# A change to a kernel

A Trainium2 kernel in Tile. Each change is traced through the code before it is run; then its result is given, and at the end why.

## The inputs

From the reference program:

~~~python
kernel_name = 'mk_conv_seq_d1_conv_nchw512_3e84c6'
def setup_inputs(seed: int = 0):
    np.random.seed(seed)
    _w = jnp.asarray
    def _rec_inputs():
        import jax
        import jax.numpy as jnp
        _gk = jax.random.key(seed)
        x = -0.0001732 + 1 * jax.random.normal(jax.random.fold_in(_gk, 1), (4, 512, 48, 48), jnp.float32)
        return x
    x = _rec_inputs()
    def _L0_conv_setup():
        import math
        import jax, jax.numpy as jnp
        import numpy as np
        EPS = 1e-05
        NUM_GROUPS = 32
        def _group_norm(x, scale, bias):
            b, c, h, w = x.shape
            xr = x.reshape(b, NUM_GROUPS, c // NUM_GROUPS, h, w)
            mean = xr.mean(axis=(2, 3, 4), keepdims=True)
            var = xr.var(axis=(2, 3, 4), keepdims=True)
            xn = ((xr - mean) * jax.lax.rsqrt(var + EPS)).reshape(b, c, h, w)
            return xn * scale[None, :, None, None] + bias[None, :, None, None]
        key = jax.random.key(seed)
        ks = jax.random.split(key, 4)
        B, C, H, W = (4, 512, 48, 48)
        return {'x': jax.random.normal(ks[0], (B, C, H, W), dtype=jnp.float32), 'gn_scale': jnp.ones((C,), dtype=jnp.float32), 'gn_bias': jnp.zeros((C,), dtype=jnp.float32), 'qkv_w': jax.random.normal(ks[1], (3 * C, C), dtype=jnp.float32) * (1.0 / math.sqrt(C)), 'qkv_b': jnp.zeros((3 * C,), dtype=jnp.float32), 'proj_w': jax.random.normal(ks[2], (C, C), dtype=jnp.float32) * (1.0 / math.sqrt(C)), 'proj_b': jnp.zeros((C,), dtype=jnp.float32), 'num_heads': 8}
    _L0_conv_all = _L0_conv_setup()
    _L0_conv_in = {k: v for k, v in _L0_conv_all.items() if k in ('gn_scale', 'gn_bias', 'qkv_w', 'qkv_b', 'proj_w', 'proj_b', )}
    del _L0_conv_all
    return {
        "x": x,
        "L0_conv_gn_scale": _L0_conv_in["gn_scale"],
        "L0_conv_gn_bias": _L0_conv_in["gn_bias"],
        "L0_conv_qkv_w": _L0_conv_in["qkv_w"],
        "L0_conv_qkv_b": _L0_conv_in["qkv_b"],
        "L0_conv_proj_w": _L0_conv_in["proj_w"],
        "L0_conv_proj_b": _L0_conv_in["proj_b"],
    }
~~~

## The kernel

This version passes the check below. Parts that the changes do not touch are left out, as marked.

~~~python
import math
from collections import deque
from contextlib import ExitStack
import numpy as np
import concourse.bass as bass
import concourse.tile as tile
from concourse import mybir
from concourse._compat import with_exitstack
from concourse.masks import make_identity
F32 = mybir.dt.float32
F32R = mybir.dt.float32r
F16 = mybir.dt.float16
# ... lines 13 to 15 left out
AX = mybir.AxisListType
PSUM = bass.MemoryType.PSUM
DRAM = bass.MemoryType.DRAM
B, C, T = 4, 512, 48 * 48
HEADS, D = 8, 64
GROUP = C // 32
EPS = 1e-5
P = 128
NC = C // P
NPAIR = HEADS // 2
NG = B * NPAIR
NT = T // P
SCALE = float(np.float16(1.0 / math.sqrt(math.sqrt(D))))
BURST = 3
BEHIND = 2
LAG = 2
GTB = 384
GNB = T // GTB
GTPB = GTB // P
QB = 512
QBLOCKS = [(o, min(QB, T - o)) for o in range(0, T, QB)]
NQ = len(QBLOCKS)
SUM_MIN, SUM_MAX = 256.0, 60000.0
# ... lines 39 to 50 left out
):
    nc = tc.nc
    const = ctx.enter_context(tc.tile_pool(name="const", bufs=1))
    xpool = ctx.enter_context(tc.tile_pool(name="xpool", bufs=2))
    blkp = ctx.enter_context(tc.tile_pool(name="blkp", bufs=2))
    apool = ctx.enter_context(tc.tile_pool(name="apool", bufs=5))
    ppool = ctx.enter_context(tc.tile_pool(name="ppool", bufs=4))
    work = ctx.enter_context(tc.tile_pool(name="work", bufs=2))
    ps_s = ctx.enter_context(tc.tile_pool(name="ps_s", bufs=2, space=PSUM))
    ps_av = ctx.enter_context(tc.tile_pool(name="ps_av", bufs=1, space=PSUM))
    ps_m = ctx.enter_context(tc.tile_pool(name="ps_m", bufs=2, space=PSUM))
    ps_w = ctx.enter_context(tc.tile_pool(name="ps_w", bufs=1, space=PSUM))
    def load_x(b):
        chunks = []
# ... lines 65 to 75 left out
    bproj = const.tile([P, NC], F32, name="bproj")
# ... lines 77 to 82 left out
    for part in (1, 0, 2):
# ... lines 84 to 120 left out
    sums = []
# ... lines 122 to 135 left out
            pm = ps_w.tile([P, NC], F32, tag="pw", name=f"gmean_{b}")
# ... lines 137 to 145 left out
            pv = ps_w.tile([P, NC], F32, tag="pw", name=f"gvar_{b}")
# ... lines 147 to 162 left out
    def pair_items(g):
        b, pr = divmod(g, NPAIR)
        ke, ko, qe, qo, vv = kq[g % 2]
        hn, pw = {}, {}
# ... lines 167 to 182 left out
                pw[name] = ps_w.tile([P, GTB], F32, tag="pw", name=f"{name}_{g}")
# ... lines 184 to 198 left out
        def put_qk(part, j, even, odd):
            def done(ps):
                col = part * NPAIR + pr
                for lo, t in ((0, even), (D, odd)):
                    nc.scalar.activation(
                        t[lo : lo + D, bass.ts(j, GTB)],
                        ps[lo : lo + D, :],
                        AF.Identity,
                        bias=bqk[lo : lo + D, col : col + 1],
                        scale=SCALE,
                    )
            return done
# ... lines 211 to 215 left out
                pt = ps_w.tile([P, GTPB, 2, D], F16, tag="pw", name=f"vtr_{g}_{j}")
# ... lines 217 to 243 left out
            pt = ps_w.tile([P, GTB], F32, tag="pw", name=f"mt_{g}_{j}")
# ... lines 245 to 257 left out
        for j in range(GNB):
# ... lines 259 to 265 left out
            for i in range(GTPB):
                for s in range(GNB):
                    items.append(
                        (0.35, lambda j=j, i=i, s=s, mx=mx: max_tile(j, i, s, mx[0]))
                    )
            items.append((0.3, lambda j=j, mx=mx: put_max(j, mx[0])))
            items.append(("block", j))
        return items
    atts = {}
    def proj_items(b, j):
        cols = bass.ts(j, GTB)
        at, pw = {}, {}
        def load():
            at[0] = blkp.tile([P, NC, GTB], F32, tag="blk", name=f"a32_{b}_{j}")
            for c in range(NC):
                nc.gpsimd.tensor_copy(at[0][:, c, :], atts[b * NPAIR + c][:, cols])
        def one(o, c):
            if c == 0:
                pw[o] = ps_w.tile([P, GTB], F32, tag="pw", name=f"pr_{b}_{j}_{o}")
            nc.tensor.matmul(
                pw[o],
                wproj[:, c, bass.ts(o, P)],
# ... lines 288 to 291 left out
            if c == NC - 1:
                xt = xs[b][o][:, cols]
                nc.vector.scalar_tensor_tensor(
                    xt, pw[o], bproj[:, o : o + 1], xt, ALU.add, ALU.add
                )
                nc.sync.dma_start(out[b, bass.ts(o, P), cols], xt)
        items = [(0.0, load)]
        for o in range(NC):
            for c in range(NC):
                items.append((0.64, lambda o=o, c=c: one(o, c)))
        return items
    def attend(g, items):
        ke, ko, qe, qo, vv = kq[g % 2]
        heads = ((ke, qe, D + 2), (ko, qo, P))
        att = apool.tile([P, T], F16, tag="att", name=f"att_{g}")
        atts[g] = att
        steps = [(j, h, s) for j in range(GNB) for h in range(2) for s in range(NT // 2)]
        total = sum(w for w, _ in items) or 1.0
        done, nxt = 0.0, 0
        pt, av, avs = {}, {}, {}
        def scores(k):
            j, h, s = steps[k]
            kk, qq, rows = heads[h]
            ps = ps_s.tile([P, 2, 512], F32, tag="ps", name=f"ps_{g}_{k}")
            for i in range(2):
                nc.tensor.matmul(
                    ps[:, i, :GTB],
                    kk[0:rows, bass.ts(2 * s + i, P)],
                    qq[0:rows, bass.ts(j, GTB)],
# ... lines 321 to 324 left out
            nc.scalar.activation(pt[k], ps[:, :, :GTB], AF.Exp)
        def values(k):
            j, h, s = steps[k]
            if s == 0:
                av[0] = ps_av.tile([D + 1, GTB], F32, tag="av", name=f"av_{g}_{j}_{h}")
            for i in range(2):
                nc.tensor.matmul(
                    av[0],
                    vv[:, 2 * s + i, h, :],
                    pt[k][:, i, :],
                    start=(s == 0 and i == 0),
                    stop=(s == NT // 2 - 1 and i == 1),
                )
            del pt[k]
            if s < NT // 2 - 1:
                return
            if h == 0:
                avs[j] = work.tile([P, GTB], F32, tag="avs", bufs=3, name=f"avs_{g}_{j}")
            sm = sums[(j // 2) % 2]
            r = 32 * (2 * (j % 2) + h)
            nc.vector.tensor_copy(avs[j][h * D : (h + 1) * D, :], av[0][0:D, :])
            nc.scalar.copy(sm[r : r + 1, :], av[0][D : D + 1, :])
            if h == 0 or j % 2 == 0:
                return
            inv = work.tile([P, GTB], F32, tag="inv", name=f"inv_{g}_{j}")
            nc.vector.reciprocal(inv[0:97, :], sm[0:97, :])
            for jj in (j - 1, j):
                r = 64 * (jj % 2)
                ib = work.tile([P, GTB], F32, tag="ib", name=f"ib_{g}_{jj}")
                nc.gpsimd.partition_broadcast(ib, inv[r + 32 : r + 33, :], P)
                nc.gpsimd.partition_broadcast(ib[0:D, :], inv[r : r + 1, :], D)
                nc.gpsimd.tensor_tensor(
                    att[:, bass.ts(jj, GTB)], avs[jj], ib, ALU.mult
                )
        n = len(steps)
        for k in range(n + LAG):
# ... lines 361 to 363 left out
            while nxt < len(items) and done <= share:
                w, run = items[nxt]
                run()
                done += w
                nxt += 1
            if k >= LAG:
                values(k - LAG)
        while nxt < len(items):
            items[nxt][1]()
            nxt += 1
    def merged(items, at_block):
        found = []
        for it in items:
            if it[0] == "block":
                found += at_block(it[1])
            else:
                found.append(it)
        return found
    nothing = lambda j: []
    for _, run in norm_items(0) + merged(pair_items(0), nothing):
        run()
    last = B * NPAIR - 1
    for g in range(last + 1):
        b, pr = divmod(g, NPAIR)
        items = []
        if pr == 1 and b + 1 < B:
            xs[b + 1] = load_x(b + 1)
        if pr == 2 and b + 1 < B:
            items += norm_items(b + 1)
        if g < last:
# ... lines 394 to 398 left out
    for j in range(GNB):
        for _, run in proj_items(B - 1, j):
            run()
@with_exitstack
def fast_path(
    ctx: ExitStack,
    tc: tile.TileContext,
    flag,
# ... lines 407 to 414 left out
):
    nc = tc.nc
    const = ctx.enter_context(tc.tile_pool(name="const", bufs=1))
    xpool = ctx.enter_context(tc.tile_pool(name="xpool", bufs=1))
    qkp = ctx.enter_context(tc.tile_pool(name="qkp", bufs=3))
    vpool = ctx.enter_context(tc.tile_pool(name="vpool", bufs=1))
    apool = ctx.enter_context(tc.tile_pool(name="apool", bufs=8))
    ppool = ctx.enter_context(tc.tile_pool(name="ppool", bufs=3))
    work = ctx.enter_context(tc.tile_pool(name="work", bufs=2))
    small = ctx.enter_context(tc.tile_pool(name="small", bufs=2))
    dram = ctx.enter_context(tc.tile_pool(name="dram", bufs=4, space=DRAM))
    ps_s = ctx.enter_context(tc.tile_pool(name="ps_s", bufs=3, space=PSUM))
    ps_av = ctx.enter_context(tc.tile_pool(name="ps_av", bufs=1, space=PSUM))
    ps_w = ctx.enter_context(tc.tile_pool(name="ps_w", bufs=1, space=PSUM))
    hn = {}
    def load_x(b, j, c, engine):
        o, n = QBLOCKS[j]
        t = xpool.tile([P, n], F32, tag=f"x{c}_{j}", name=f"x_{b}_{c}_{j}")
        engine.dma_start(t, x[b, bass.ts(c, P), o : o + n])
# ... lines 434 to 437 left out
    gsc = const.tile([P, NC], F32, name="gsc")
    gbi = const.tile([P, NC], F32, name="gbi")
    bqkv = const.tile([P, 3 * NC], F32, name="bqkv")
    bproj = const.tile([P, NC], F32, name="bproj")
    wqkv = const.tile([P, NC, 3 * C], F32, name="wqkv")
# ... lines 443 to 445 left out
    nc.gpsimd.dma_start(bproj, proj_b)
    def load_w(part, cols, engine):
        cols = slice(part * C + cols.start, part * C + cols.stop)
        engine.dma_start(
# ... lines 450 to 452 left out
    for c in range(NC):
        for j in range(NQ):
# ... lines 455 to 460 left out
    bv = const.tile([P, C], F32, name="bv")
    brow = dram.tile([1, C], F32, tag="brow", bufs=1, name="brow")
# ... lines 463 to 467 left out
    whi = const.tile([P, NC, C], F32R, name="whi")
    wlo = const.tile([P, NC, C], F32R, name="wlo")
    wproj = {}
    def load_wproj(c):
        wproj[c] = work.tile([P, C], F32, tag="res", bufs=3, name=f"wproj_{c}")
        nc.sync.dma_start(wproj[c], proj_wT[bass.ts(c, P), :])
    def split_wproj(c):
        w = wproj.pop(c)
        nc.vector.tensor_copy(whi[:, c, :], w)
        nc.vector.tensor_tensor(
            wlo[:, c, :], w, whi[:, c, :].bitcast(F32), ALU.subtract
        )
    gmat = const.tile([P, P // GROUP, GROUP], F32, name="gmat")
    nc.gpsimd.memset(gmat, 1.0 / GROUP)
    for sign, base in ((1, 0), (-1, GROUP - 1)):
        nc.gpsimd.affine_select(
            out=gmat,
            in_=gmat,
            compare_op=ALU.is_ge,
            fill=0.0,
            base=base,
            pattern=[[-sign * GROUP, P // GROUP], [0, GROUP]],
            channel_multiplier=sign,
        )
    gmat2 = gmat.rearrange("p g j -> p (g j)")
    mhalf = const.tile([P, NC], F32, name="mhalf")
    nc.gpsimd.memset(mhalf, -0.5)
    ones = const.tile([P, 1], F32, name="ones")
# ... lines 496 to 502 stand in the diff
        if alone[0]:
            return ps_s.tile([P, 2, QB], F32, tag="ps", name=name)[:, 0, :]
        return ps_w.tile([P, QB], F32, tag="pw", name=name)
    stat, coef = {}, {}
    ALL = range(NC)
    def stats(b, j, c):
        if b not in stat:
            stat[b] = (
                small.tile([P, NC, NQ, 6], F32, tag="st", bufs=1, name=f"st_{b}"),
                small.tile([P, NC, 2], F32, tag="mv", name=f"mv_{b}"),
            )
        nc.vector.bn_stats(stat[b][0][:, c, j, :], hn[b, c, j])
    def aggregate(b, chunks=ALL):
        st, mv = stat[b]
        for c in chunks:
            nc.vector.bn_aggr(mv[:, c, :], st[:, c].rearrange("p j s -> p (j s)"))
    def columns(b, chunks, *names):
        for n in names:
            if (n, b) not in coef:
                coef[n, b] = small.tile([P, NC], F32, tag=n, name=f"{n}_{b}")
        return [coef[n, b][:, chunks[0] : chunks[-1] + 1] for n in names]
    def group_mean(b, bank, chunks=ALL):
        mv = stat[b][1][:, chunks[0] : chunks[-1] + 1]
        pm = bank[:, : len(chunks)]
# ... lines 527 to 530 left out
        nc.vector.tensor_tensor(dev2, dev, dev, ALU.mult)
        nc.vector.tensor_tensor(var, mv[:, :, 1], dev2, ALU.add)
    def group_rstd(b, bank, chunks=ALL):
        pv = bank[:, : len(chunks)]
        veps, rstd, var = columns(b, chunks, "veps", "rstd", "gvar")
        nc.tensor.matmul(pv, gmat2, var, start=True, stop=True)
        nc.vector.tensor_scalar(veps, pv, EPS, None, ALU.add)
        nc.gpsimd.tensor_tensor(rstd, veps, mhalf[:, : len(chunks)], ALU.pow)
    def coefficients(b, chunks=ALL):
# ... lines 540 to 543 left out
        nc.vector.tensor_tensor(ga, rstd, gsc[:, cs], ALU.mult)
        nc.vector.tensor_tensor(mga, mean, ga, ALU.mult)
        nc.vector.tensor_tensor(gb, gbi[:, cs], mga, ALU.subtract)
    def norm(b, j, c):
        t = hn[b, c, j]
        ga, gb = columns(b, (c,), "ga", "gb")
        nc.vector.tensor_scalar(t, t, ga, gb, ALU.mult, ALU.add)
    def norm_chunk(b, c):
        ga, gb = columns(b, (c,), "ga", "gb")
        for j in range(NQ):
            t = hn[b, c, j]
            nc.scalar.activation(t, t, AF.Identity, bias=gb, scale=ga)
    def piece(us, run, first=False, last=False, when=None):
        return [us, run, first, last, when, 0, NG]
    def chain_pieces(us, one, steps):
        def run(chunks):
            for c in chunks:
                one(c)
        return [
            piece(us * len(chunks), lambda chunks=chunks: run(chunks), i == 0, last)
            for i, chunks in enumerate(steps)
            for last in (i == len(steps) - 1,)
# ... lines 566 to 569 left out
    def qk_steps(g, part, j, bank=None):
        b, pr = divmod(g, NPAIR)
        o, n = QBLOCKS[j]
        pw = {0: bank}
        def one(c):
# ... lines 575 to 578 left out
            if c == 0 and bank is None:
                pw[0] = chain_bank(f"pqk_{g}_{part}_{j}")
            w0 = part * C + pr * P
            for lo in (0, D):
                nc.tensor.matmul(
                    pw[0][lo : lo + D, :n],
                    wqkv[:, c, w0 + lo : w0 + lo + D],
# ... lines 586 to 589 left out
            if c == NC - 1:
                col = part * NPAIR + pr
                nc.vector.tensor_scalar(
                    qk[g][part][:, o : o + n],
# ... lines 594 to 596 left out
                    ALU.add,
                    ALU.mult,
                )
        return one
    def qk_chain(g, part, j):
        n = QBLOCKS[j][1]
        steps = qk_steps(g, part, j)
        return chain_pieces(n / 600.0, steps, HALVES if n == QB else WHOLE)
    vv = {}
    def v_chain(b, half, i):
        cols = bass.ts(half, C // 2)
        pw = {}
        def one(a):
            if a == 0:
# ... lines 611 to 614 left out
                pw[0] = chain_bank(f"pv_{b}_{half}_{i}").rearrange(
                    "p (a n) -> p a n", a=2
                )
            at = (i + a) * P % QB
            for c in range(NC):
                for lo in (0, D):
                    nc.tensor.matmul(
                        pw[0][lo : lo + D, a, :],
                        hn[b, c, i * P // QB][:, at + lo : at + lo + D],
                        wqkv[:, c, 2 * C + half * C // 2 :][:, : C // 2],
                        start=(c == 0),
                        stop=(c == NC - 1),
                    )
            if a == 1:
                nc.vector.tensor_tensor(
                    vv[b, half][:, i : i + 2, :],
                    pw[0],
                    bv[:, cols].unsqueeze(1).to_broadcast((P, 2, C // 2)),
                    ALU.add,
                )
        return chain_pieces(1.72, one, (range(1), range(1, 2)))
    now = [0]
    tasks, loads = deque(), deque()
    normed, turn = {}, {}
    atts, res, at32 = {}, {}, {}
    proj_list = [
        (j, range(m, m + QB // n))
        for j, (_, n) in enumerate(QBLOCKS)
        for m in range(0, NC, QB // n)
    ]
    def rows_of(dram_tensor, b, j, chunks):
        o, n = QBLOCKS[j]
        found = dram_tensor[b, chunks[0] * P : (chunks[-1] + 1) * P, o : o + n]
# ... lines 648 to 655 stand in the diff
                [P, QB], F32, tag="res", bufs=3, name=f"r_{b}_{j}_{chunks[0]}"
            )
# ... lines 658 to 726 stand in the diff
        for j, (o, n) in enumerate(QBLOCKS):
            count = NT * n // QB // BURST
            stream += [(g, j, k, k == count - 1) for k in range(count)]
    per_pair = len(stream) // NG
    per_batch = per_pair * NPAIR
    def scores(u):
        g, j, k, _ = u
        o, n = QBLOCKS[j]
        per = QB // n
        qt, kt = qk[g]
        pt = ppool.tile([P, BURST, 2, QB], F16, tag="p", name=f"p_{g}_{j}_{k}")
        for r in range(BURST):
            ps = ps_s.tile([P, 2, QB], F32, tag="ps", name=f"ps_{g}_{j}_{k}_{r}")
            for a in range(per):
                i = (k * BURST + r) * per + a
                for h in range(2):
                    rows = slice(h * D, (h + 1) * D)
                    nc.tensor.matmul(
                        ps[:, h, a * n : (a + 1) * n],
                        kt[rows, bass.ts(i, P)],
                        qt[rows, o : o + n],
                        start=True,
                        stop=True,
                    )
            nc.scalar.activation(pt[:, r], ps, AF.Exp)
        pts[u] = pt
    def values(u):
        g, j, k, last = u
        b, pr = divmod(g, NPAIR)
        o, n = QBLOCKS[j]
        per = QB // n
        pt = pts.pop(u)
        if k == 0:
            if j == 0:
                atts[g] = apool.tile([P, T], F16, tag="att", name=f"att_{g}")
            av[0] = ps_av.tile([P, QB], F32, tag="av", name=f"av_{g}_{j}")
        for r in range(BURST):
            for a in range(per):
                i = (k * BURST + r) * per + a
                for h in range(2):
                    lo = h * D
                    nc.tensor.matmul(
                        av[0][lo : lo + D, :n],
                        vv[b, pr // 2][:, i, pr % 2 * P + lo : pr % 2 * P + lo + D],
                        pt[:, r, h, a * n : (a + 1) * n],
# ... lines 772 to 789 stand in the diff
        if k == 1:
            acc[g, j] = [
                work.tile(
                    [P, BURST, 2, QB], F16, tag="acc", bufs=1, name=f"acc_{g}_{j}"
                )
            ]
        t = acc[g, j][0]
        nc.vector.tensor_tensor(t, before, pt, ALU.add)
        if last:
# ... lines 799 to 808 stand in the diff
            for r in range(t.shape[1])
            for a in range(per)
        ]
        for i, (t, r, a) in enumerate(steps):
            for h in range(2):
                lo = h * D
                nc.tensor.matmul(
                    sl[lo : lo + D, :n],
                    ones16,
                    t[:, r, h, a * n : (a + 1) * n],
# ... lines 819 to 848 stand in the diff
            nc.gpsimd.tensor_scalar(t, sm, limit, None, op)
            nc.gpsimd.tensor_tensor(ok, ok, t, ALU.mult)
    def invert(g, j):
        n = QBLOCKS[j][1]
        per = n // P
        inv = small.tile([P, 2, QB // P], F32, tag="inv", name=f"inv_{g}_{j}")
        nc.vector.reciprocal(inv[:, :, :per], sums[g, j][:, :, :per])
        row = dram.tile([2, QB], F32, tag="row", name=f"row_{g}_{j}")
        nc.sync.dma_start(
            row[:, :n].rearrange("h (p i) -> p h i", i=per), inv[:, :, :per]
        )
        rowd[g, j] = row
    def spread(g, j):
        n = QBLOCKS[j][1]
        row = rowd.pop((g, j))
        ib = work.tile([P, QB], F32, tag="rows", name=f"ib_{g}_{j}")
        for h in range(2):
            nc.sync.dma_start(
                ib[h * D : (h + 1) * D, :n], row[h : h + 1, :n].to_broadcast((D, n))
            )
        ibs[g, j] = ib
    def divide(g, j):
        o, n = QBLOCKS[j]
        nc.gpsimd.tensor_tensor(
            atts[g][:, o : o + n],
            avx.pop((g, j))[:, :n],
            ibs.pop((g, j))[:, :n],
            ALU.mult,
        )
    beside = []
    def put(pieces, after=0, need=NG):
# ... lines 880 to 887 stand in the diff
            for c in range(NC):
                tasks.append((now[0] + 3, lambda c=c: stats(b, j, c)))
            if j == NQ - 1:
                tasks.append((now[0] + 3, lambda: step(aggregate, b)))
        loads.append((now[0] + 1, run))
    def step(run, b, *args):
        run(b, *args)
        turn[run, b] = now[0]
    def follows(run, b):
        return lambda: turn.get((run, b), now[0]) < now[0]
    def norm_bank(b):
        return ps_s.tile([P, 2, QB], F32, tag="ps", name=f"norm_{b}")[:, 0, :]
    def group_scale(b):
        group_rstd(b, norm_bank(b))
        tasks.append((now[0] + 1, lambda: coefficients(b)))
        for j in range(NQ):
            for c in range(NC):
                def run(j=j, c=c):
                    norm(b, j, c)
                    normed[b, j, c] = now[0]
                tasks.append((now[0] + 1, run))
    def do_tasks(room):
        n = now[0]
        while loads and loads[0][0] <= n:
            loads.popleft()[1]()
        while tasks and tasks[0][0] <= n and room > 0:
# ... lines 914 to 921 stand in the diff
            pieces = v_chain(b, half, i)
            last = (b, i * P // QB, NC - 1)
            if half == 0:
                pieces[0][4] = lambda last=last: normed.get(last, now[0]) < now[0]
            put(pieces, (g - 2) * per_pair + 1, g)
    ends = [i for i, u in enumerate(stream) if u[3]]
    projs = {(b, j): proj_pieces(b, j) for b in range(B) for j in range(NQ)}
# ... lines 929 to 935 stand in the diff
    def put_proj(b, j, *which):
# ... lines 937 to 942 stand in the diff
        if b == 0:
            for j in range(NQ):
                if j < NC:
                    put_run(load_wproj, j)
                if j > 0:
                    put_run(split_wproj, j - 1)
                put_qk(g + 1, 1, (j,))
                put_qk(g + 1, 0, (j,))
        put_qk(g + 2, 1)
        put_qk(g + 2, 0)
# ... lines 953 to 974 stand in the diff
                put_convert(old, 0)
            put_qk(g + 3, 1, (j,))
            put_qk(g + 3, 0, (j,))
            put_run(reload, b + 1, j)
        norms = [
            (
                lambda b=b: step(group_mean, b + 1, norm_bank(b + 1)),
                follows(aggregate, b + 1),
            ),
            (lambda b=b: group_scale(b + 1), follows(group_mean, b + 1)),
        ]
        if b > 0:
            for j in range(3):
                put_proj(old, j)
                put_convert(old, j + 1)
            put_proj(old, 3, 0)
            put_run(norms[0][0], when=norms[0][1])
            put_proj(old, 3, 1)
            put_run(norms[1][0], when=norms[1][1])
            put_proj(old, 3, 2, 3)
            put_convert(old, 4)
        else:
            for run, when in norms:
                put_run(run, when=when)
        put_v(b + 1, 0)
        if b > 0:
            put_proj(old, 4)
        put_qk(g + 4, 1)
        put_qk(g + 4, 0)
        put_qk(g + 5, 1)
        put_qk(g + 5, 0)
    six = [(1, j) for j in range(NQ)] + [(0, 0)]
    banks = [
        ps_s.tile([P, 2, QB], F32, tag="ps", name=f"ps_{i}") for i in range(3)
    ]
    chains = [qk_steps(0, *a, banks[i // 2][:, i % 2, :]) for i, a in enumerate(six)]
    def all_stats(c):
        for j in range(NQ):
            stats(0, j, c)
        aggregate(0, (c,))
    def small_bank(name):
        return ps_w.tile([P, QB], F32, tag="pw", name=name)
    all_stats(0)
    group_mean(0, small_bank("mean_0"), (0,))
    group_rstd(0, small_bank("var_0"), (0,))
    all_stats(1)
    for c in range(NC):
# ... lines 1022 to 1025 left out
        for i, chain in enumerate(chains):
            chain(c)
            if c + 1 < NC and i == 0:
                group_mean(0, small_bank(f"mean_0_{c + 1}"), (c + 1,))
            if c + 1 < NC and i == 2:
                group_rstd(0, small_bank(f"var_0_{c + 1}"), (c + 1,))
    for j in range(1, NQ):
        for p in qk_chain(0, 0, j):
# ... lines 1034 to 1037 left out
    alone[0] = False
    credit = [0.0]
    def issue():
        us, run = beside.pop(0)[:2]
        run()
        credit[0] -= us
    def fill(n):
        now[0] = n
        idle = beside and beside[0][4] and not beside[0][4]()
        do_tasks(
            (2 if idle else 0)
            if ended(n - 1)
            else (2 if idle else 1) if ended(n - BEHIND - 1) else 4 if idle else 2
        )
        rate, work = 0.0, 0.0
        for us, _, _, _, _, _, need in beside:
            work += us
            left = min(need * per_pair, len(stream)) - n
            rate = max(rate, work / max(left, 1))
        credit[0] = min(credit[0] + rate, 4.0)
        closed = False
        while beside:
            us, _, first, last, when, after, _ = beside[0]
            if after > n or (first and closed) or (when and not when()):
                break
            if credit[0] < us / 2:
                break
            issue()
            closed = closed or last
    def wanted(g):
        while any(p[6] <= g for p in beside):
            while loads:
                loads.popleft()[1]()
            while tasks:
                tasks.popleft()[1]()
            issue()
# ... lines 1074 to 1083 stand in the diff
            add(stream[n - 1])
        if summed:
# ... lines 1086 to 1096 stand in the diff
        if ended(n - BEHIND - 4) and stream[n - BEHIND - 4][:2] in ibs:
# ... lines 1098 to 1122 stand in the diff
    keep = ctx.enter_context(tc.tile_pool(name="keep", bufs=1))
    flag = keep.tile([1, 1], I32, name="flag")
    kinds = mybir.EngineType
    engines = {kinds.PE, kinds.DVE, kinds.Pool, kinds.SP, kinds.Activation}
    with tc.manual_schedule(engines=engines):
        fast_path(tc, flag, *args)
    fails = nc.values_load(
        flag[0:1, 0:1],
        min_val=0,
        max_val=1,
        skip_runtime_bounds_check_because="it is the result of a comparison",
    )
    with tc.If(fails > 0):
        general_path(tc, *args)
def kernel(
    x,
    L0_conv_gn_scale,
    L0_conv_gn_bias,
    L0_conv_qkv_w,
    L0_conv_qkv_b,
    L0_conv_proj_w,
    L0_conv_proj_b,
):
# ... lines 1146 to 1149 left out
    arrays = {
        "x_dram": np.ascontiguousarray(np.asarray(x).reshape(B, C, T)),
# ... lines 1152 to 1159 left out
    args = [
        nc.dram_tensor(n, a.shape, mybir.dt.from_np(a.dtype), kind="ExternalInput").ap()
        for n, a in arrays.items()
    ]
    out = nc.dram_tensor("out_dram", (B, C, T), F32, kind="ExternalOutput").ap()
    with tile.TileContext(nc) as tc:
        group_norm_attention(tc, *args, out)
    r = run_bass_kernel_spmd(nc, [arrays], core_ids=[0])
    return r.results[0]["out_dram"].reshape(B, C, 48, 48)
~~~

## The check

Each version is built for the chip and then run in the instruction-level simulator with its race detector on. The run must end, and the outputs must be finite and agree with the reference within bounds. A version can fail by a data race, a semaphore race, a deadlock, NaN or inf, wrong values, a read of memory that it has not written, or a refusal by the build. The simulator fills memory that was never written with NaN and refuses most reads of bytes that still belong to an earlier tile. Tile gives a tile its slot at its first write; tiles of one tag take their slots in the order in which the code first writes them, while other ready work may be reordered; a deadlock over slots is found when the kernel is built.

## Change 1, to the kernel above

~~~diff
--- before.py
+++ after.py
@@ -496,7 +496,7 @@
     nc.gpsimd.memset(ones, 1.0)
     ones16 = const.tile([P, D], F16, name="ones16")
     nc.gpsimd.memset(ones16, 1.0)
-    fine = const.tile([P, 2, QB // P], F32, name="fine")
+    fine = const.tile([P, 2 * QB // P], F32, name="fine")
     nc.gpsimd.memset(fine, 1.0)
     alone = [True]
     def chain_bank(name):
@@ -648,8 +648,8 @@
         return found.rearrange("(m p) n -> p m n", p=P)
     def residual(b, j, chunks):
         n = QBLOCKS[j][1]
-        if at_end(b, j):
-            tag = f"x{chunks[0]}_{j - NQ + 2}"
+        if in_two(b, j):
+            tag = f"x{chunks[0]}_{(j - NQ + 2) % 3}"
             xt = xpool.tile([P, QB], F32, tag=tag, name=f"r_{b}_{j}_{chunks[0]}")
         else:
             xt = work.tile(
@@ -658,69 +658,80 @@
         xt = xt.rearrange("p (m n) -> p m n", n=n)
         nc.sync.dma_start(xt, rows_of(x, b, j, chunks))
         res[b, j, chunks[0]] = xt
-    def at_end(b, j):
+    def in_two(b, j):
+        return b == B - 1 and j >= NQ - 3
+    def left_over(b, j):
         return b == B - 1 and j >= NQ - 2
-    def att32(b, j, pairs=range(NC)):
+    def att32(b, j, pairs=range(NC), engine=None):
         o, n = QBLOCKS[j]
-        if (b, j) not in at32:
-            if at_end(b, j):
-                at32[b, j] = [
-                    xpool.tile([P, n], F32R, tag=f"x{c}_{j}", name=f"a32_{b}_{j}_{c}")
-                    for c in range(NC)
-                ]
+        for c in pairs:
+            if left_over(b, j):
+                t = xpool.tile([P, n], F32R, tag=f"x{c}_{j}", name=f"a32_{b}_{j}_{c}")
             else:
                 t = work.tile(
-                    [P, NC, QB], F32R, tag="a32", bufs=1, name=f"a32_{b}_{j}"
+                    [P, QB], F32R, tag=f"a32_{c}", bufs=1, name=f"a32_{b}_{j}_{c}"
                 )
-                at32[b, j] = [t[:, c, :n] for c in range(NC)]
-        for c in pairs:
-            engine = nc.vector if direct(b * NPAIR + c, j) else nc.gpsimd
-            engine.tensor_copy(at32[b, j][c], atts[b * NPAIR + c][:, o : o + n])
-    def proj_chain(b, j, m, ps):
+            at32[b, j, c] = t[:, :n]
+            (engine or nc.gpsimd.tensor_copy)(
+                at32[b, j, c], atts[b * NPAIR + c][:, o : o + n]
+            )
+    def proj_chain(b, j, m, ps, pairs=range(NC)):
         n = QBLOCKS[j][1]
-        for c in range(NC):
-            for i, w in enumerate((whi, wlo)):
-                nc.tensor.matmul(
-                    ps[:, :n],
-                    w[:, c, bass.ts(m, P)],
-                    at32[b, j][c],
-                    start=(c == 0 and i == 0),
-                    stop=(c == NC - 1 and i == 1),
-                )
+        steps = [(c, w) for c in pairs for w in (whi, wlo)]
+        for i, (c, w) in enumerate(steps):
+            nc.tensor.matmul(
+                ps[:, :n],
+                w[:, c, bass.ts(m, P)],
+                at32[b, j, c],
+                start=(i == 0),
+                stop=(i == len(steps) - 1),
+            )
+    FIRST, LAST = range(NC - 1), range(NC - 1, NC)
+    def proj_run(b, j, chunks, pairs=range(NC), bank=None):
+        n = QBLOCKS[j][1]
+        if bank is None:
+            bank = chain_bank(f"pr_{b}_{j}_{chunks[0]}")
+        places = [bank[:, i * n : (i + 1) * n] for i in range(len(chunks))]
+        for m, ps in zip(chunks, places):
+            proj_chain(b, j, m, ps, pairs)
+        xt = res[b, j, chunks[0]]
+        def evacuate():
+            if pairs == LAST:
+                ps = bank[:, : len(chunks) * n].rearrange("p (m n) -> p m n", n=n)
+                nc.vector.tensor_tensor(xt, ps, xt, ALU.add)
+            else:
+                for i, m in enumerate(chunks):
+                    bias = bproj[:, m : m + 1]
+                    nc.vector.scalar_tensor_tensor(
+                        xt[:, i], places[i], bias, xt[:, i], ALU.add, ALU.add
+                    )
+        def store(engine=nc.sync):
+            engine.dma_start(rows_of(out, b, j, chunks), xt)
+        return evacuate, store
+    def proj_piece(b, j, chunks, pairs=range(NC)):
+        def run():
+            evacuate, store = proj_run(b, j, chunks, pairs)
+            evacuate()
+            if pairs != FIRST:
+                loads.append((now[0] + 1, store))
+        return piece(QB / 290.0 * len(pairs) / NC, run, True, True)
     def proj_pieces(b, j):
-        n = QBLOCKS[j][1]
-        def run(chunks):
-            bank = chain_bank(f"pr_{b}_{j}_{chunks[0]}")
-            places = [bank[:, i * n : (i + 1) * n] for i in range(len(chunks))]
-            for m, ps in zip(chunks, places):
-                proj_chain(b, j, m, ps)
-            xt = res.pop((b, j, chunks[0]))
-            for i, m in enumerate(chunks):
-                nc.vector.scalar_tensor_tensor(
-                    xt[:, i], places[i], bproj[:, m : m + 1], xt[:, i], ALU.add, ALU.add
-                )
-            loads.append(
-                (
-                    now[0] + 1,
-                    lambda: nc.sync.dma_start(rows_of(out, b, j, chunks), xt),
-                )
-            )
         def ahead(k):
-            if k < len(proj_list) and not at_end(b, proj_list[k][0]):
+            if k < len(proj_list) and not in_two(b, proj_list[k][0]):
                 residual(b, *proj_list[k])
-        convert = [
-            piece(0.0, lambda: att32(b, j, (NC - 1,) if at_end(b, j) else range(NC)))
-        ]
+        def start():
+            att32(b, j, LAST if in_two(b, j) else range(NC))
+            if j == 0:
+                ahead(0)
         chains = []
         for k, (jj, chunks) in enumerate(proj_list):
             if jj != j:
                 continue
+            pairs = LAST if in_two(b, j) else range(NC)
             chains.append(
-                [piece(0.0, lambda k=k: ahead(k)) for k in ([0] if k == 0 else [])]
-                + [piece(0.0, lambda k=k: ahead(k + 1))]
-                + [piece(QB / 290.0, lambda chunks=chunks: run(chunks), True, True)]
+                [piece(0.0, lambda k=k: ahead(k + 1)), proj_piece(b, j, chunks, pairs)]
             )
-        return convert, chains
+        return [piece(0.0, start)], chains
     av, acc, pts, avx, sums, rowd, ibs = {}, {}, {}, {}, {}, {}, {}
     stream = []
     for g in range(NG):
@@ -772,18 +783,16 @@
                         start=(i == 0),
                         stop=(i == NT - 1),
                     )
-        if last:
+        if last and u is not stream[-1]:
             avx[g, j] = work.tile([P, QB], F32, tag="avx", name=f"avx_{g}_{j}")
             nc.vector.tensor_copy(avx[g, j][:, :n], av[0][:, :n])
-    def direct(g, j):
-        return g == NG - 1 and j >= NQ - 2
     def add(u):
         g, j, k, last = u
         pt = pts[u]
         if k == 0:
             acc[g, j] = [pt]
             return
-        if direct(g, j) and (last or j == NQ - 1):
+        if j >= NQ - 2 and g == NG - 1 and (last or j == NQ - 1):
             acc[g, j].append(pt)
             return
         before = acc[g, j][0]
@@ -799,10 +808,12 @@
             for r in range(1, BURST):
                 nc.vector.tensor_tensor(t[:, 0], t[:, 0], t[:, r], ALU.add)
             acc[g, j] = [t[:, :1]]
-    def add_up(g, j):
+    def add_up(g, j, bank=None):
         o, n = QBLOCKS[j]
         per = QB // n
-        sl = ps_av.tile([P, QB], F32, tag="av", name=f"sl_{g}_{j}")
+        sl = bank
+        if bank is None:
+            sl = ps_av.tile([P, QB], F32, tag="av", name=f"sl_{g}_{j}")
         steps = [
             (t, r, a)
             for t in acc.pop((g, j))
@@ -819,30 +830,27 @@
                     start=(i == 0),
                     stop=(i == len(steps) - 1),
                 )
-        def rows():
-            sx = work.tile([P, QB], F32, tag="rows", name=f"slx_{g}_{j}")
-            nc.vector.tensor_copy(sx[:, :n], sl[:, :n])
-            sm = small.tile([P, 2, QB // P], F32, tag="sums", name=f"sums_{g}_{j}")
-            for h in range(2):
-                nc.sync.dma_start(sm[:, h, : n // P], sx[h * D : h * D + 1, :n])
-            sums[g, j] = sm
-            return sx
-        if direct(g, j):
-            source = rows() if n == QB else sl
-            inv = work.tile([P, QB], F32, tag="rows", name=f"inv_{g}_{j}")
-            nc.vector.reciprocal(inv[:, :n], source[:, :n])
-            engine = nc.vector if source is sl else nc.gpsimd
-            engine.tensor_tensor(
-                atts[g][:, o : o + n], avx.pop((g, j))[:, :n], inv[:, :n], ALU.mult
-            )
-            if source is sl:
-                rows()
-        else:
-            rows()
+        return sl
+    def rows(g, j, sl):
+        o, n = QBLOCKS[j]
+        sx = work.tile([P, QB], F32, tag="rows", name=f"slx_{g}_{j}")
+        nc.vector.tensor_copy(sx[:, :n], sl[:, :n])
+        sm = small.tile([P, 2, QB // P], F32, tag="sums", name=f"sums_{g}_{j}")
+        for h in range(2):
+            nc.sync.dma_start(sm[:, h, : n // P], sx[h * D : h * D + 1, :n])
+        sums[g, j] = sm
+        return sx
+    def divide_here(g, j, source, products, engine):
+        o, n = QBLOCKS[j]
+        inv = work.tile([P, QB], F32, tag="rows", name=f"inv_{g}_{j}")
+        nc.vector.reciprocal(inv[:, :n], source[:, :n])
+        engine.tensor_tensor(
+            atts[g][:, o : o + n], products[:, :n], inv[:, :n], ALU.mult
+        )
     def check_sums(g, j):
         n = QBLOCKS[j][1]
         sm = sums[g, j][:, :, : n // P]
-        ok = fine[:, :, : n // P]
+        ok = fine.rearrange("p (h i) -> p h i", h=2)[:, :, : n // P]
         for op, limit in ((ALU.is_ge, SUM_MIN), (ALU.is_le, SUM_MAX)):
             t = small.tile([P, 2, QB // P], F32, tag="in", name=f"in_{g}_{j}")
             t = t[:, :, : n // P]
@@ -880,8 +888,8 @@
         for p in pieces:
             p[5], p[6] = after, need
         beside.extend(pieces)
-    def put_run(run, *args, when=None):
-        put([piece(0.05, lambda: run(*args), when=when)])
+    def put_run(run, *args, when=None, after=0):
+        put([piece(0.05, lambda: run(*args), when=when)], after)
     def reload(b, j):
         def run():
             load_block(b, j)
@@ -914,8 +922,9 @@
             tasks.popleft()[1]()
             room -= 1
     def put_qk(g, part, blocks=range(NQ)):
+        after = g - 1 if g == NG - NPAIR + 1 else g - 2
         for j in blocks:
-            put(qk_chain(g, part, j), (g - 2) * per_pair - 1, g)
+            put(qk_chain(g, part, j), after * per_pair - 1, g)
     def put_v(b, half):
         for i in range(0, NT, 2):
             g = b * NPAIR + 2 * half
@@ -929,7 +938,7 @@
     def ready(b, j):
         if b < B - 1:
             return BEHIND + 6
-        return BEHIND + (2 if j >= NQ - 2 else 5)
+        return BEHIND + 5
     def put_convert(b, j):
         end = ends[((b + 1) * NPAIR - 1) * NQ + j]
         put(projs[b, j][0], end + ready(b, j))
@@ -937,6 +946,14 @@
         end = ends[((b + 1) * NPAIR - 1) * NQ + j]
         for i in which or range(len(projs[b, j][1])):
             put(projs[b, j][1][i], end + ready(b, j) + 1)
+    def residuals(b, j):
+        for jj, chunks in proj_list:
+            if jj == j:
+                residual(b, j, chunks)
+    def put_first(b, j):
+        for jj, chunks in proj_list:
+            if jj == j:
+                put([proj_piece(b, j, chunks, FIRST)])
     for b in range(B):
         g = b * NPAIR
         old = b - 1
@@ -953,22 +970,29 @@
         put_v(b, 1)
         if b == B - 1:
             put_qk(g + 3, 1)
-            put_qk(g + 3, 0)
+            put_qk(g + 3, 0, range(NQ - 1))
             put_convert(old, 0)
+            put_qk(g + 3, 0, (NQ - 1,))
             for j in range(NQ):
                 put_proj(old, j)
                 if j + 1 < NQ:
                     put_convert(old, j + 1)
-            for j in range(NQ - 2):
-                put_convert(b, j)
-                put_proj(b, j)
-                if j < 2:
-                    for jj, chunks in proj_list:
-                        if jj == NQ - 2 + j:
-                            put_run(residual, b, jj, chunks)
-                    put_run(att32, b, NQ - 2 + j, range(NC - 1))
-            put_convert(b, NQ - 2)
-            put_proj(b, NQ - 2)
+                if j in (0, 2):
+                    jj = NQ - 2 + j // 2
+                    late = ends[(NG - 2) * NQ + jj] + BEHIND + 6
+                    put_run(residuals, b, jj)
+                    put_run(att32, b, jj, FIRST, after=late)
+            put_first(b, NQ - 2)
+            put_convert(b, 0)
+            put_proj(b, 0)
+            put_run(residuals, b, NQ - 3)
+            put_first(b, NQ - 1)
+            put_convert(b, 1)
+            put_proj(b, 1)
+            put_run(att32, b, NQ - 3, FIRST)
+            put_first(b, NQ - 3)
+            put_convert(b, NQ - 3)
+            put_proj(b, NQ - 3)
             continue
         for j in range(NQ):
             if j == 3 and b > 0:
@@ -1074,10 +1098,12 @@
             credit[0] = max(credit[0], 0.0)
     ended = lambda n: 0 <= n < len(stream) and stream[n][3]
     end = len(stream)
+    late = ends[-2]
     for n in range(end):
-        summed = stream[n - BEHIND - 1][:2] if ended(n - BEHIND - 1) else None
+        summed = n - BEHIND - 1 != late and ended(n - BEHIND - 1)
         if summed:
-            add_up(*summed)
+            u = stream[n - BEHIND - 1]
+            rows(*u[:2], add_up(*u[:2]))
         wanted(stream[n][0])
         scores(stream[n])
         if n > 0:
@@ -1086,11 +1112,10 @@
             fill(n)
         if n >= BEHIND:
             values(stream[n - BEHIND])
-        if ended(n - BEHIND - 2):
+        if n - BEHIND - 2 != late and ended(n - BEHIND - 2):
             check_sums(*stream[n - BEHIND - 2][:2])
-            if not direct(*stream[n - BEHIND - 2][:2]):
-                invert(*stream[n - BEHIND - 2][:2])
-        if ended(n - BEHIND - 3) and not direct(*stream[n - BEHIND - 3][:2]):
+            invert(*stream[n - BEHIND - 2][:2])
+        if ended(n - BEHIND - 3):
             spread(*stream[n - BEHIND - 3][:2])
             if n >= end - per_pair:
                 divide(*stream[n - BEHIND - 3][:2])
@@ -1098,25 +1123,45 @@
             divide(*stream[n - BEHIND - 4][:2])
         if not summed:
             fill(n)
-    alone[0] = True
+        if n == late + BEHIND:
+            g, j = stream[late][:2]
+            sx = rows(g, j, add_up(g, j))
+            divide_here(g, j, sx, avx[g, j], nc.gpsimd)
+    g, b, j = NG - 1, B - 1, NQ - 1
+    n = QBLOCKS[j][1]
     add(stream[-1])
-    for u in stream[-BEHIND:]:
-        values(u)
-    check_sums(NG - 1, NQ - 2)
-    add_up(NG - 1, NQ - 1)
-    att32(B - 1, NQ - 1, (NC - 1,))
-    for pieces in projs[B - 1, NQ - 1][1]:
-        beside.extend(pieces)
+    values(stream[-2])
+    check_sums(g, NQ - 2)
     while beside:
         issue()
-        while loads:
-            loads.popleft()[1]()
-    check_sums(NG - 1, NQ - 1)
+    while loads:
+        loads.popleft()[1]()
+    att32(b, NQ - 2, LAST, nc.scalar.copy)
+    values(stream[-1])
+    sl = add_up(g, j, small_bank("sl_last"))
+    divide_here(g, j, sl, av[0], nc.vector)
+    att32(b, j, LAST, nc.vector.tensor_copy)
+    fines = work.tile([P, QB], F32, tag="rows", name="fines")[:, : fine.shape[1] + n]
+    ok = fines[:, fine.shape[1] :]
+    nc.vector.tensor_copy(fines[:, : fine.shape[1]], fine)
+    nc.vector.tensor_scalar(ok, sl[:, :n], SUM_MIN, None, ALU.is_ge)
+    nc.vector.scalar_tensor_tensor(ok, sl[:, :n], SUM_MAX, ok, ALU.is_le, ALU.mult)
     good = small.tile([P, 1], F32, tag="good", bufs=1, name="good")
-    nc.vector.tensor_reduce(good, fine.rearrange("p h i -> p (h i)"), AX.X, ALU.add)
-    pf = chain_bank("count")[:1, :1]
+    nc.vector.tensor_reduce(good, fines, AX.X, ALU.add)
+    rest = [(jj, chunks) for jj, chunks in proj_list if left_over(b, jj)]
+    ends_of = []
+    for i, (jj, chunks) in enumerate(rest):
+        if i % 2 == 0:
+            banks = ps_s.tile([P, 2, QB], F32, tag="ps", name=f"rest_{i}")
+        ends_of.append(proj_run(b, jj, chunks, LAST, banks[:, i % 2, :]))
+    pf = small_bank("count")[:1, :1]
     nc.tensor.matmul(pf, good, ones, start=True, stop=True)
-    nc.vector.tensor_scalar(flag, pf, float(2 * QB) - 0.5, None, ALU.is_lt)
+    for i, (evacuate, store) in enumerate(ends_of):
+        evacuate()
+        store(nc.scalar if i % 2 else nc.sync)
+        if i == NC - 1:
+            every = P * fines.shape[1]
+            nc.vector.tensor_scalar(flag, pf, every - 0.5, None, ALU.is_lt)
 @with_exitstack
 def group_norm_attention(ctx: ExitStack, tc: tile.TileContext, *args):
     nc = tc.nc
~~~

### Trace

1. The hunks in order.
   - `fine` becomes a flat [P, 8] tile.
   - `residual` uses `in_two` (b=3, j=2,3,4) and the tags `x{c}_{(j-3)%3}`: j=2 gives `_2`, j=3 gives `_0`, j=4 gives `_1`.
   - `att32` splits tag `a32` into `a32_0..3` (bufs=1), or uses `x{c}_3` and `x{c}_4` for left-over blocks. It takes an engine argument.
   - `proj_chain` takes `pairs`. `proj_run`, `proj_piece` and FIRST/LAST passes are new, and `ahead(0)` moves into the convert piece.
   - `values` skips the last `avx`; `add_up`, `rows` and `divide_here` are split.
   - `put_qk` delays g=13; `residuals` and `put_first` are new; the b=3 order of `beside` is rewritten.
   - The main loop special-cases `late`.
   - The tail drains `beside`, then `loads`. It finishes blocks 3 and 4 from `ps_s` banks and counts 264 columns of `fines`.

2. Constants. T=2304 gives NQ=5 (four blocks of 512, one of 256) and NT=18. Steps per pair are 6·4+3=27, so the stream has 432 steps. `proj_list` has 18 entries: k=0..3 for j=0, 4..7 for j=1, and so on, with two for j=4. `ends[-2]` is 428.

3. Do the xpool tags collide? Residuals of blocks 3, 4 and 2 take x tags 0, 1 and 2; FIRST/LAST copies of blocks 3 and 4 take tags 3 and 4. The previous owners are `hn[3,c,j]`, whose last readers are `put_v(b, 1)` and the `put_qk(g + 3, ...)` chains. `beside` is popped from the front, and `put_qk(g + 3, 0, (NQ - 1,))` is queued before the loop holding `put_run(residuals, ...)`. That order closes it.

4. Tags `a32_c`, bufs=1: `put_convert(b, 1)` follows `put_proj(b, 0)`, and `put_run(att32, b, NQ - 3, FIRST)` follows `put_proj(b, 1)`. All readers of an older tile are issued before the next write. Total bytes are unchanged (4 × 2 KiB against 8 KiB).

5. Does FIRST read a finished `atts[14]`? `late = ends[(NG - 2) * NQ + jj] + BEHIND + 6` is end+8, while `divide` for pair 14 runs at end+6 (`n - BEHIND - 4`). It is divided first.

6. The `av` bank at the end: `add_up` for block 3 runs at n=430, after `values(stream[428])` copied `avx`. The tile `av_15_4` starts at n=431 from step 429. Within the tail, `av[0]` is read by `divide_here` after `values(stream[-1])`, and `sl_last` lives in `ps_w`, so no second `av` tile is needed. The order holds.

7. The count: `fines` is 8+256=264 columns wide, in a 512-wide tile. All are written by `tensor_copy`, `tensor_scalar` and `scalar_tensor_tensor` before `tensor_reduce`, and `every` is 128·264. Each VectorE instruction takes at most one PSUM tensor; `divide_here` reads `av[0]` from PSUM with `inv` in SBUF. Legal.

8. The `rest` banks: six chains over three `ps_s` tiles, bufs=3. Block 4's two chains share a bank one after the other, the first being complete when the second's `start` clears bits; the Trainium skill's PSUM page says only bits are cleared, not data. Sound.

9. The tail drain next. The old loop popped `loads` after every `issue()`. The new one is `while beside: issue()` and only then `while loads: loads.popleft()[1]()`. Stores now sit in `loads` until every remaining piece has been issued. How much is left in `beside` at n=432?

10. The piece `put_run(att32, b, 3, FIRST, after=late)` has late = ends[73]+8. Pair 14 starts at 378 and its block 3 ends at 401, so late is 409. `fill` breaks on `after > n`, hence nothing behind it goes before fill 409. `wanted(g)` does not force it either, since need defaults to NG=16 and g reaches 15.

11. Chains queued behind it: old blocks 1..4 (4+4+4+2=14), FIRST of block 3 (4), proj(3,0) (4), FIRST of block 4 (2), proj(3,1) (4), then FIRST and LAST of block 2. Each `proj_piece` is `True, True`, and `if after > n or (first and closed) ...: break` admits one per fill. Fills 409..431 are 23. Numbered from 0, proj(3,1) holds places 24..27. All four lie in the tail on any credit schedule, because the bound needs no rate.

12. Run them by hand. For b=3, j=1, `in_two` is false, so residuals take `work` tag "res", bufs=3. Call the tiles r4..r7; r4 was loaded by `ahead(4)` in group k=3, and proj(3,0) took at most place 21, so its stores were popped by fill 431. The tail then issues: `ahead(5)` loads r5; chain 4 evacuates r4 and appends store 4 to `loads`; `ahead(6)` loads r6; chain 5 appends store 5; `ahead(7)` loads r7. The three slots hold r4, r5 and r6.

13. Can r7 get a slot? r4 is released only after its last access, `engine.dma_start(rows_of(out, b, j, chunks), xt)` with `engine=nc.sync`. That store comes from `while loads`, after all of `beside`. The r7 load, `nc.sync.dma_start(xt, rows_of(x, b, j, chunks))`, stands earlier on the same SP queue. `fast_path` runs under `tc.manual_schedule(engines=engines)`, which includes SP and, by its name, keeps the written order. The load waits for a store queued behind it; r5 and r6 are held the same way.

14. Do normal fills avoid this? There a store goes out at `now[0] + 1`, before the next chain, so at most three tiles are live. Only the tail loses the drain.

15. Weighing: tags, banks and the count hold. The "res" ring does not: four proj(3,1) chains need four live tiles in three slots. It depends on SP keeping program order, which the manual schedule implies. The forecast is a slot deadlock found at the build.

Verdict before the run: it deadlocks (chance of passing: 12 in 100).

### Result

The version deadlocked.

~~~text
DeadlockException: Deadlock detected!
Tile r_3_1_3_15995 (needed by I-15996, InstDMACopy from kernel.py::659) is waiting for a slot of tag 'res' of pool 'work' (bufs=3); all of that tag's slots are held by r_3_1_0_15813, r_3_1_1_15971, r_3_1_2_15983.
Tile pr_3_2_0_16023 (needed by I-16024, InstMatmult from kernel.py::682) is waiting for a slot of tag 'pw' of pool 'ps_w' (bufs=1); all of that tag's slots are held by pr_3_1_3_16007.
If the tiles on a line above must be live at the same time, raise bufs= for their tag or give some of them another tag.
  line 1210, in kernel: with tile.TileContext(nc) as tc:
~~~

## Trying a fix

Steps 12 and 13 found it: `r_3_1_3` waits for tag 'res' (`bufs=3`), held by `r_3_1_0`, `r_3_1_1` and `r_3_1_2`. `pr_3_2_0` waits behind `pr_3_1_3`, whose evacuation needs `r_3_1_3`. The tail must drain `loads` after each `issue()`.

~~~diff
--- before.py
+++ after.py
@@ -1135,6 +1135,6 @@
     while beside:
         issue()
-    while loads:
-        loads.popleft()[1]()
+        while loads:
+            loads.popleft()[1]()
     att32(b, NQ - 2, LAST, nc.scalar.copy)
     values(stream[-1])
~~~

Each store now enters the SP queue before the next residual load. A store pending from the last `fill` would add one live tile, so at most three of tag 'res' are live at once. The 'pw' wait should go with it. No tile or byte is added. The risk is a fault behind the deadlock, in the last evacuations, the 264-column count or the 'rows' ring; recounting those showed nothing wrong. Chance of passing: 87 in 100.

The patched version passed the check.

The run confirms a cure for the check; the patched version was not run on a chip. It gives up only the tail's deferral of stores behind all of `beside`. "must drain `loads` after each `issue()`" is too strong: a drain before each, with the last one kept after the loop, would serve. "Each store now enters the SP queue before the next residual load" fails for a store pending from the last `fill`, which the tail's first piece may precede.

## Why change 1 failed

The deciding rule comes from the message: a tile waits for a slot of its tag, and all slots are held. Before the change, the tail's `while beside:` loop emptied `loads` after each `issue()`, so a chain's store was written before the next piece. The second line is a consequence, since the waiting evacuation keeps the one `pw` slot.

On a chip. The build stops while the instructions are being ordered, so no program exists and nothing reaches a chip.

The trace in hindsight. Steps 9 to 13 decided it.

Step 5 is false in "`divide` for pair 14 runs at end+6". For blocks 3 and 4 the divide runs at end+5 (406 and 409), by the branch `n >= end - per_pair`, with 432-27=405. It still comes before end+8.

Step 8 is false in "Block 4's two chains share a bank": they are i=4 and i=5, in `banks[:, 0, :]` and `banks[:, 1, :]`. Only the two chunks inside each chain share one.

Step 12's "at most place 21, so its stores were popped by fill 431" did not follow, since 430 is only the earliest fill for place 21. The message shows no r_3_0 tile holding a slot. Step 13 guessed written order from a name; the message bears out the slot cycle, and the patched version passed once the stores were written inside the loop.

To carry over. When a change moves a deferred-store queue's drain out of the loop that issues the work, count the tiles of the tag that stay live until their stores, and compare that with bufs.
